# A change to a kernel

A Trainium2 kernel in Tile. Each change is traced through the code before it is run; then its result is given, and at the end why.

## The inputs

The reference program's inputs, by name, type and shape:

~~~text
x: float32 [16, 256, 2048]
ctx_4096: float32 [16, 256, 2048]
L0_xattn_Wq: float32 [512, 256]
L0_xattn_Wk: float32 [512, 256]
L0_xattn_Wv: float32 [512, 256]
L0_xattn_Wo: float32 [256, 512]
L0_xattn_bo: float32 [256]
L0_xattn_g: float32 [1, 256, 1]
L0_ffn_W_res: float32 [16, 2048]
L0_ffn_W_pre: float32 [4, 2048]
L0_ffn_W_post: float32 [4, 2048]
L0_ffn_H_res_base: float32 [4, 4]
L0_ffn_H_pre_base: float32 [4]
L0_ffn_H_post_base: float32 [4]
L0_ffn_gate: float32 [1]
L0_ffn_W_branch: float32 [512, 512]
~~~

## The kernel

This version passes the check below.

~~~python
import math
from contextlib import ExitStack
import concourse.bass as bass
import concourse.tile as tile
from concourse import bass_isa, mybir
from concourse.masks import make_identity
from concourse._compat import with_exitstack
F32 = mybir.dt.float32
F16 = mybir.dt.float16
BF16 = mybir.dt.bfloat16
I32 = mybir.dt.int32
AF = mybir.ActivationFunctionType
ALU = mybir.AluOpType
AX = mybir.AxisListType
PSUM = bass.MemoryType.PSUM
LN_EPS = 1e-05
RMS_EPS = 1.1920929e-07
SINK_ITERS = 50
KN = dict(HP=100, SP=3, GL=2, OL=3, AB=25, PR="QOKGXFCS", EH="V", MP=0, L2="S", XL=2, SL=0, SM="V", CO=1,
          TG="k:k q:q g:g po:o pt:o p1:m p2:m p3:m lg:m l2:m y:y", TB="k:1 q:1 g:1 o:2 m:1 y:1")
QB = 11
QSCALE = float(2**QB)
LNQ = QB * math.log(2.0)
EXPMASK = 0x7F800000
@with_exitstack
def kernel_body(ctx: ExitStack, tc: tile.TileContext, x, cx, wqT, wkT, wvT, woT, bo, gvec,
                          w24T, base24, gate, wb, out):
    nc = tc.nc
    V, S, G, T, D = nc.vector, nc.scalar, nc.gpsimd, nc.tensor, nc.sync
    NB, C, N = x.shape
    P = 128
    NC = C // P
    NJ = 2
    H = N // NJ
    NA = H // P
    HID = wqT.shape[1]
    NI = HID // P
    NH = 8
    DH = HID // NH
    NO = 24
    NS = 8
    cp = ctx.enter_context(tc.tile_pool(name="cp", bufs=1))
    sp = ctx.enter_context(tc.tile_pool(name="sp", bufs=1))
    pp = ctx.enter_context(tc.tile_pool(name="pp", bufs=1, space=PSUM))
    def st(shape, dt, tag, name, bufs):
        return sp.tile(shape, dt, tag=tag, name=name, bufs=bufs)
    def pt(shape, use, name):
        tag = TG[use]
        return pp.tile(shape, F32, tag=tag, name=name, bufs=TB[tag])
    TG = dict(e.split(":") for e in KN["TG"].split())
    TB = {a: int(n) for a, n in (e.split(":") for e in KN["TB"].split())}
    S.preload_act_table_set("natural_log_exp_and_others")
    ident = cp.tile([P, P], F32, tag="ident", name="ident")
    make_identity(nc, ident)
    sel = cp.tile([2 * NO, NO], F32, tag="sel", name="sel")
    D.dma_start(out=sel[0:NO, :], in_=ident[0:NO, 0:NO])
    D.dma_start(out=sel[NO:2 * NO, :], in_=ident[0:NO, 0:NO])
    wq = cp.tile([P, NC, HID], F32, tag="wq", name="wq")
    D.dma_start(out=wq, in_=wqT.rearrange("(c p) h -> p c h", p=P))
    wv = cp.tile([P, NC, HID], F32, tag="wv", name="wv")
    wo = cp.tile([P, NI, C], F32, tag="wo", name="wo")
    wkh = cp.tile([P, NC, HID], F16, tag="wkh", name="wkh")
    wkl = cp.tile([P, NC, HID], F16, tag="wkl", name="wkl")
    wbh = cp.tile([P, 4, HID], F16, tag="wbh", name="wbh")
    wbl = cp.tile([P, 4, HID], F16, tag="wbl", name="wbl")
    w24 = cp.tile([P, N // P, 2 * NO], F16, tag="w24", name="w24")
    bo8 = cp.tile([P, C], F32, tag="bo8", name="bo8")
    g16 = cp.tile([P, NC], F32, tag="g16", name="g16")
    bas = cp.tile([P, NO], F32, tag="bas", name="bas")
    gg = cp.tile([P, 1], F32, tag="gg", name="gg")
    og = cp.tile([P, 1], F32, tag="og", name="og")
    nhalf = cp.tile([P, 4], F32, tag="nhalf", name="nhalf")
    G.memset(nhalf, -0.5)
    zero4 = cp.tile([P, NA], F32, tag="zero4", name="zero4")
    G.memset(zero4, 0.0)
    ws = {}
    def pow2_scale(amax, expo, name, clamp=(2.0**-60, 2.0**60)):
        t = cp.tile([P, 3], F32, tag=name, name=name)
        V.tensor_scalar(t[:, 0:1], amax, clamp[0], clamp[1], ALU.max, ALU.min)
        V.tensor_single_scalar(t[:, 0:1].bitcast(I32), t[:, 0:1].bitcast(I32), EXPMASK, ALU.bitwise_and)
        V.tensor_scalar(t[:, 2:3], t[:, 0:1], float(2.0**-expo), None, ALU.mult)
        V.reciprocal(t[:, 1:2], t[:, 2:3])
        return t[:, 1:2], t[:, 2:3]
    def split_weight(src, parts, hi, lo, name, free):
        am = cp.tile([P, 2], F32, tag=name + "m", name=name + "m")
        V.tensor_reduce(am[:, 0:1], src, AX.XY, ALU.max, apply_absolute_value=True)
        G.partition_all_reduce(am[:, 1:2], am[:, 0:1], P, bass_isa.ReduceOp.max)
        s, inv = pow2_scale(am[:, 1:2], 11, name + "s")
        V.tensor_scalar(hi, src, s, None, ALU.mult)
        V.scalar_tensor_tensor(lo, src, s, hi, ALU.mult, ALU.subtract)
        ws[name] = inv
    wktmp = st([P, NC, HID], F32, "e32", "wktmp", 1)
    D.dma_start(out=wktmp, in_=wkT.rearrange("(c p) h -> p c h", p=P))
    split_weight(wktmp, NC, wkh, wkl, "wk", HID)
    def load_rest():
        D.dma_start(out=wv, in_=wvT.rearrange("(c p) h -> p c h", p=P))
        D.dma_start(out=wo, in_=woT.rearrange("(i p) o -> p i o", p=P))
        S.dma_start(out=bo8, in_=bo)
        S.dma_start(out=g16, in_=gvec.rearrange("(c p) -> p c", p=P))
        S.dma_start(out=bas, in_=base24)
        S.dma_start(out=gg, in_=gate)
        V.tensor_single_scalar(bo8, bo8, 0.125, ALU.mult)
        V.tensor_single_scalar(g16, g16, math.sqrt(C), ALU.mult)
        e = cp.tile([P, 4], F32, tag="sg", name="sg")
        V.tensor_scalar(e[:, 0:1], gg, -1.0, 80.0, ALU.mult, ALU.min)
        S.activation(e[:, 1:2], e[:, 0:1], AF.Exp)
        V.tensor_single_scalar(e[:, 2:3], e[:, 1:2], 1.0, ALU.add)
        V.reciprocal(gg, e[:, 2:3])
        V.tensor_mul(og, gg, e[:, 1:2])
        wbt = st([P, 2, HID], F32, "q32", "wbt0", 2)
        wbt2 = st([P, 2, HID], F32, "q32", "wbt1", 2)
        wr = wb.rearrange("(k p) h -> p k h", p=P)
        am = cp.tile([P, 4], F32, tag="wbm", name="wbm")
        for q, t in enumerate((wbt, wbt2)):
            D.dma_start(out=t, in_=wr[:, 2 * q:2 * q + 2, :])
            V.tensor_reduce(am[:, q:q + 1], t, AX.XY, ALU.max, apply_absolute_value=True)
        V.tensor_max(am[:, 2:3], am[:, 0:1], am[:, 1:2])
        G.partition_all_reduce(am[:, 3:4], am[:, 2:3], P, bass_isa.ReduceOp.max)
        s, inv = pow2_scale(am[:, 3:4], 11, "wbs")
        ws["wb"] = inv
        for q, t in enumerate((wbt, wbt2)):
            hi, lo = wbh[:, 2 * q:2 * q + 2, :], wbl[:, 2 * q:2 * q + 2, :]
            V.tensor_scalar(hi, t, s, None, ALU.mult)
            V.scalar_tensor_tensor(lo, t, s, hi, ALU.mult, ALU.subtract)
        wt = st([P, N // P, NO], F32, "q32", "w24t", 2)
        D.dma_start(out=wt, in_=w24T.rearrange("(a p) m -> p a m", p=P))
        split_weight(wt, N // P, w24[:, :, 0:NO], w24[:, :, NO:2 * NO], "w24", NO)
    cdiag = []
    for q in range(2):
        t = cp.tile([P, P], F32, tag=f"cdiag{q}", name=f"cdiag{q}")
        G.memset(t, 0.0)
        cdiag.append(t)
    B = [dict() for _ in range(NB)]
    def ctx_load(b, j):
        t = st([P, NC, H], F32, "c32", f"c32_{b}_{j}", 1)
        D.dma_start(out=t, in_=cx[b, :, j * H:(j + 1) * H].rearrange("(c p) n -> p c n", p=P))
        B[b][("c32", j)] = t
    def ctx_prep(b, j):
        t = B[b].pop(("c32", j))
        sm = st([P, 12], F32, "csm", f"csm_{b}_{j}", 4)
        ch = st([P, NC, 2, H], F16, "ch", f"ch_{b}_{j}", 2)
        S.activation(ch[:, :, 0, :], t, AF.Square, accum_out=sm[:, 0:1])
        G.partition_all_reduce(sm[:, 1:2], sm[:, 0:1], P, bass_isa.ReduceOp.add)
        V.tensor_scalar(sm[:, 2:3], sm[:, 1:2], 2.0**-60, 2.0**100, ALU.max, ALU.min)
        V.tensor_scalar(sm[:, 2:3].bitcast(I32), sm[:, 2:3].bitcast(I32), 1, EXPMASK,
                        ALU.logical_shift_right, ALU.bitwise_and)
        V.tensor_scalar(sm[:, 3:4], sm[:, 2:3], float(2.0**(127 - 64 - 9 - 4)), None, ALU.mult)
        V.reciprocal(sm[:, 4:5], sm[:, 3:4])
        V.tensor_mul(sm[:, 5:6], sm[:, 3:4], ws["wk"])
        ct = st([P, 2, NA, C], F16, "ct", f"ct_{b}_{j}", 2)
        for c in range(NC):
            S.activation(ch[:, c, 0, :], t[:, c, :], AF.Copy, scale=sm[:, 4:5])
            V.scalar_tensor_tensor(ch[:, c, 1, :], t[:, c, :], sm[:, 4:5], ch[:, c, 0, :], ALU.mult, ALU.subtract)
            D.dma_start_transpose(out=ct.rearrange("p h a c -> p (h a) c")[:, :, c * P:(c + 1) * P],
                                  in_=ch[:, c].rearrange("p h n -> p (h n)"))
        B[b][("ch", j)], B[b][("ct", j)], B[b][("csm", j)] = ch, ct, sm
    def k_step(b, i, j):
        ch, sm = B[b][("ch", j)], B[b][("csm", j)]
        ps = pt([P, H], "k", f"pk_{b}_{i}_{j}")
        hs = slice(i * P, (i + 1) * P)
        for q in range(H // 512):
            ns = slice(q * 512, (q + 1) * 512)
            n = 0
            for c in range(NC):
                for w, r in ((wkh, 0), (wkh, 1), (wkl, 0)):
                    T.matmul(ps[:, ns], lhsT=w[:, c, hs], rhs=ch[:, c, r, ns], start=(n == 0), stop=(n == 5))
                    n += 1
        if j == 0:
            kb = st([P, 12], F32, "kb", f"kb_{b}_{i}", 8)
            B[b][("kb", i)] = kb
        kb = B[b][("kb", i)]
        with tc.high_priority(KN["HP"]):
            V.tensor_reduce(kb[:, 4 + j:5 + j], ps, AX.X, ALU.max, negate=True)
            V.tensor_scalar(kb[:, j:j + 1], kb[:, 4 + j:5 + j], sm[:, 5:6], LNQ, ALU.mult, ALU.add)
            e = st([P, H], F32, "e32", f"e32_{b}_{i}_{j}", 1)
            S.activation(e, ps, AF.Exp, bias=kb[:, j:j + 1], scale=sm[:, 5:6], accum_out=kb[:, 2 + j:3 + j])
        eh = st([P, 2, H], F16, "eh", f"eh_{b}_{i}_{j}", 1)
        if KN["EH"] == "X":
            S.activation(eh[:, 0, :], ps, AF.Exp, bias=kb[:, j:j + 1], scale=sm[:, 5:6])
        elif KN["EH"] == "S":
            S.copy(eh[:, 0, :], e)
        else:
            V.tensor_copy(eh[:, 0, :], e)
        G.tensor_tensor(eh[:, 1, :], e, eh[:, 0, :], ALU.subtract)
        eT = st([P, 2 * NA, P], F16, "eT", f"eT_{b}_{i}_{j}", 2)
        D.dma_start_transpose(out=eT, in_=eh.rearrange("p h n -> p (h n)"))
        B[b][("eT", i, j)] = eT
    def g_step(b, i, j):
        eT, ct = B[b].pop(("eT", i, j)), B[b][("ct", j)]
        ps = pt([P, C], "g", f"pg_{b}_{i}_{j}")
        n = 0
        for a in range(NA):
            for w, r in ((0, 0), (0, 1), (1, 0)):
                T.matmul(ps, lhsT=eT[:, w * NA + a, :], rhs=ct[:, r, a, :],
                         start=(n == 0), stop=(n == 3 * NA - 1))
                n += 1
        with tc.high_priority(KN["HP"]):
            if j == 0:
                if i == 0:
                    B[b]["p32"] = st([P, NI, C], F32, "p32", f"p32_{b}", 1)
                    B[b]["pm"] = st([P, 12], F32, "pm", f"pm_{b}", 3)
                S.copy(B[b]["p32"][:, i, :], ps)
            else:
                row_end(b, i, ps)
    def row_end(b, i, ps):
        kb = B[b].pop(("kb", i))
        p32, pm = B[b]["p32"], B[b]["pm"]
        V.tensor_tensor(kb[:, 6:7], kb[:, 0:1], kb[:, 1:2], ALU.min)
        V.tensor_scalar(kb[:, 4:6], kb[:, 0:2], kb[:, 6:7], None, ALU.subtract)
        S.activation(kb[:, 7:9], kb[:, 4:6], AF.Exp, scale=-1.0)
        V.tensor_mul(kb[:, 9:10], kb[:, 7:8], kb[:, 2:3])
        V.scalar_tensor_tensor(kb[:, 9:10], kb[:, 8:9], kb[:, 3:4], kb[:, 9:10], ALU.mult, ALU.add)
        V.reciprocal(kb[:, 10:11], kb[:, 9:10])
        V.tensor_single_scalar(kb[:, 10:11], kb[:, 10:11], 0.125, ALU.mult)
        for j in range(NJ):
            V.tensor_scalar(kb[:, j:j + 1], kb[:, 7 + j:8 + j], B[b][("csm", j)][:, 3:4], kb[:, 10:11],
                            ALU.mult, ALU.mult)
        gs = st([P, C], F32, "r1", f"gs_{b}_{i}", 2)
        V.tensor_scalar(gs, p32[:, i, :], kb[:, 0:1], None, ALU.mult)
        V.scalar_tensor_tensor(gs, ps, kb[:, 1:2], gs, ALU.mult, ALU.add)
        p1 = pt([P, 512], "p1", f"p1_{b}_{i}")
        for c in range(NC):
            T.transpose(p1[:, c * P:(c + 1) * P], gs[:, c * P:(c + 1) * P], ident)
        gt = st([P, NC, P], F32, "r1", f"gt_{b}_{i}", 2)
        S.copy(gt.rearrange("p c h -> p (c h)"), p1[:, :C])
        p2 = pt([P, 512], "p2", f"p2_{b}_{i}")
        for c in range(NC):
            T.matmul(p2[:, :P], lhsT=wv[:, c, i * P:(i + 1) * P], rhs=gt[:, c, :], start=(c == 0), stop=(c == NC - 1))
        cd = cdiag[i % 2]
        for q in range(2):
            hs = slice(q * DH, (q + 1) * DH)
            V.tensor_copy(cd[hs, hs], p2[hs, hs])
        p3 = pt([P, 512], "p3", f"p3_{b}_{i}")
        T.matmul(p3[:, :C], lhsT=cd, rhs=wo[:, i, :], start=True, stop=True)
        V.tensor_tensor(p32[:, i, :], p3[:, :C], bo8, ALU.add)
        V.tensor_reduce(pm[:, i:i + 1], p32[:, i, :], AX.X, ALU.max, apply_absolute_value=True)
        if i == NI - 1:
            V.tensor_reduce(pm[:, 4:5], pm[:, 0:4], AX.X, ALU.max)
            G.partition_all_reduce(pm[:, 5:6], pm[:, 4:5], P, bass_isa.ReduceOp.max)
            V.tensor_scalar(pm[:, 6:7], pm[:, 5:6], 2.0**-50, 2.0**60, ALU.max, ALU.min)
            V.tensor_single_scalar(pm[:, 6:7].bitcast(I32), pm[:, 6:7].bitcast(I32), EXPMASK, ALU.bitwise_and)
            V.tensor_single_scalar(pm[:, 7:8], pm[:, 6:7], float(2.0**-11), ALU.mult)
            V.reciprocal(pm[:, 8:9], pm[:, 7:8])
            V.tensor_single_scalar(pm[:, 9:10], pm[:, 8:9], 1e-12 * QSCALE, ALU.mult)
            V.tensor_mul(pm[:, 10:11], pm[:, 9:10], pm[:, 9:10])
            ph = st([P, NI, C], F16, "ph", f"ph_{b}", 1)
            pl = st([P, NI, C], F16, "pl", f"pl_{b}", 1)
            S.activation(ph, p32, AF.Copy, scale=pm[:, 8:9])
            V.scalar_tensor_tensor(pl.rearrange("p i c -> p (i c)"), p32.rearrange("p i c -> p (i c)"),
                                   pm[:, 8:9], ph.rearrange("p i c -> p (i c)"), ALU.mult, ALU.subtract)
            B[b]["ph"], B[b]["pl"] = ph, pl
    def x_load(b):
        t = st([P, NC, N], F32, "x", f"x_{b}", 4)
        for c in range(NC):
            D.dma_start(out=t[:, c, :], in_=x[b, c * P:(c + 1) * P, :])
        B[b]["x"] = t
    def ln_stats(b, t, tag):
        sm = st([P, 16], F32, tag, f"{tag}_{b}", 4)
        for c in range(NC):
            bs = st([P, N // 512, 6], F32, "bns", f"bns_{tag}_{b}_{c}", 2)
            for q in range(N // 512):
                V.bn_stats(bs[:, q, :], t[:, c, q * 512:(q + 1) * 512])
            V.bn_aggr(sm[:, 2 * c:2 * c + 2], bs.rearrange("p q s -> p (q s)"))
        mv = sm[:, 0:4].rearrange("p (c s) -> p c s", s=2)
        V.tensor_single_scalar(sm[:, 4:6].unsqueeze(2), mv[:, :, 0:1], -1.0, ALU.mult)
        V.tensor_single_scalar(sm[:, 6:8].unsqueeze(2), mv[:, :, 1:2], LN_EPS, ALU.add)
        G.tensor_tensor(sm[:, 8:10], sm[:, 6:8], nhalf[:, 0:2], ALU.pow)
        return sm
    def ln_stats2(b):
        sm = st([P, 16], F32, "ln2", f"ln2_{b}", 4)
        t = B[b]["x"]
        V.tensor_reduce(sm[:, 4:6], B[b].pop("xs"), AX.X, ALU.add)
        V.tensor_single_scalar(sm[:, 4:6], sm[:, 4:6], -1.0 / N, ALU.mult)
        mv = sm[:, 0:4].rearrange("p (c s) -> p c s", s=2)
        V.tensor_single_scalar(mv[:, :, 0:1], sm[:, 4:6].unsqueeze(2), -1.0, ALU.mult)
        for c in range(NC):
            junk = st([P, 2 * H], BF16, "fh", f"jk_{b}_{c}", 1)
            S.activation(junk, t[:, c, :], AF.Square, bias=sm[:, 4 + c:5 + c], accum_out=sm[:, 6 + c:7 + c])
        V.tensor_single_scalar(mv[:, :, 1:2], sm[:, 6:8].unsqueeze(2), 1.0 / N, ALU.mult)
        V.tensor_single_scalar(sm[:, 6:8].unsqueeze(2), mv[:, :, 1:2], LN_EPS, ALU.add)
        G.tensor_tensor(sm[:, 8:10], sm[:, 6:8], nhalf[:, 0:2], ALU.pow)
        return sm
    def x_stats(b):
        B[b]["ln1"] = ln_stats(b, B[b]["x"], "ln1")
    def xh_step(b, q):
        t, sm = B[b]["x"], B[b]["ln1"]
        xh = st([P, NC, 256], F32, "xh", f"xh_{b}_{q}", 2)
        for c in range(NC):
            G.tensor_scalar(xh[:, c, :], t[:, c, q * 256:(q + 1) * 256], sm[:, 4 + c:5 + c], sm[:, 8 + c:9 + c],
                            ALU.add, ALU.mult)
        B[b][("xh", q)] = xh
    def q_step(b, s):
        xh = B[b].pop(("xh", s))
        q32 = st([P, 2, HID], F32, "q32", f"q32_{b}_{s}", 2)
        qs = st([P, 4, 2, NH], F32, "qs", f"qs_{b}_{s}", 4)
        for t in range(2):
            off = t * P
            ps = pt([P, HID], "q", f"pq_{b}_{s}_{t}")
            for c in range(NC):
                T.matmul(ps, lhsT=xh[:, c, off:off + P], rhs=wq[:, c, :], start=(c == 0), stop=(c == NC - 1))
            with tc.high_priority(KN["HP"]):
                V.tensor_reduce(qs[:, 0, t, :], ps.rearrange("p (h d) -> p h d", d=DH), AX.X, ALU.max, negate=True)
                for h in range(NH):
                    hs = slice(h * DH, (h + 1) * DH)
                    S.activation(q32[:, t, hs], ps[:, hs], AF.Exp, bias=qs[:, 0, t, h:h + 1],
                                 accum_out=qs[:, 1, t, h:h + 1])
        V.reciprocal(qs[:, 2], qs[:, 1])
        V.tensor_single_scalar(qs[:, 3], qs[:, 2], QSCALE, ALU.mult)
        qv = q32.rearrange("p t (h d) -> p (t h) d", d=DH)
        G.tensor_tensor(qv, qv, qs[:, 3].rearrange("p t h -> p (t h)").unsqueeze(2).to_broadcast([P, 2 * NH, DH]),
                        ALU.mult)
        qh = st([P, 2, 2, HID], F16, "qh", f"qh_{b}_{s}", 1)
        V.tensor_copy(qh[:, 0], q32)
        G.tensor_tensor(qh[:, 1], q32, qh[:, 0], ALU.subtract)
        qT = st([P, 2, 2, NI, P], F16, "qT", f"qT_{b}_{s}", 2)
        D.dma_start_transpose(out=qT.rearrange("p w t i n -> p (w t i) n"), in_=qh.rearrange("p w t n -> p (w t n)"))
        B[b][("qT", s)] = qT
    def o_step(b, s):
        qT, ph, pl, pm = B[b].pop(("qT", s)), B[b]["ph"], B[b]["pl"], B[b]["pm"]
        ps = pt([P, 2, C], "po", f"po_{b}_{s}")
        for t in range(2):
            n = 0
            for i in range(NI):
                for w, r in ((0, ph), (0, pl), (1, ph)):
                    T.matmul(ps[:, t, :], lhsT=qT[:, w, t, i, :], rhs=r[:, i, :],
                             start=(n == 0), stop=(n == 3 * NI - 1))
                    n += 1
        with tc.high_priority(KN["HP"]):
            om = st([P, 6], F32, "om", f"om_{b}_{s}", 4)
            ot = st([P, 2, C], F32, "ot", f"ot_{b}_{s}", 1)
            for t in range(2):
                S.activation(ot[:, t, :], ps[:, t, :], AF.Square, accum_out=om[:, t:t + 1])
            V.tensor_scalar(om[:, 2:4], om[:, 0:2], pm[:, 10:11], None, ALU.max)
            G.tensor_tensor(om[:, 4:6], om[:, 2:4], nhalf[:, 0:2], ALU.pow)
            for t in range(2):
                S.activation(ot[:, t, :], ps[:, t, :], AF.Copy, scale=om[:, 4 + t:5 + t])
            p2 = pt([P, NC, 2, P], "pt", f"pt_{b}_{s}")
            for c in range(NC):
                for t in range(2):
                    T.transpose(p2[:, c, t, :], ot[:, t, c * P:(c + 1) * P], ident)
            xt = B[b]["x"]
            for c in range(NC):
                xs = xt[:, c, s * 256:(s + 1) * 256]
                acc = {}
                if KN["L2"] == "S":
                    if (s, c) == (0, 0):
                        B[b]["xs"] = st([P, NC, NS], F32, "xs", f"xs_{b}", 4)
                    acc = dict(accum_out=B[b]["xs"][:, c, s:s + 1])
                V.scalar_tensor_tensor(xs, p2[:, c].rearrange("p t n -> p (t n)"), g16[:, c:c + 1], xs, ALU.mult, ALU.add,
                                       **acc)
    def f_norm(b):
        sm = ln_stats2(b) if KN["L2"] == "S" else ln_stats(b, B[b]["x"], "ln2")
        B[b]["ln2"] = sm
        V.tensor_mul(sm[:, 10:12], sm[:, 6:8], sm[:, 8:10])
        V.tensor_mul(sm[:, 12:14], sm[:, 8:10], sm[:, 8:10])
        V.tensor_mul(sm[:, 12:14].unsqueeze(2), sm[:, 12:14].unsqueeze(2),
                     sm[:, 0:4].rearrange("p (c s) -> p c s", s=2)[:, :, 1:2])
        V.tensor_single_scalar(sm[:, 12:14], sm[:, 12:14], RMS_EPS, ALU.add)
        G.tensor_tensor(sm[:, 14:16], sm[:, 12:14], nhalf[:, 0:2], ALU.pow)
        V.tensor_scalar(sm[:, 14:16], sm[:, 14:16], ws["w24"], None, ALU.mult)
        B[b]["lg"] = st([P, NC, NO], F32, "lg", f"lg_{b}", 3)
    def f_logit(b, c, j):
        xt, sm = B[b]["x"], B[b]["ln2"]
        xs = xt[:, c, j * H:(j + 1) * H]
        G.tensor_scalar(xs, xs, sm[:, 4 + c:5 + c], sm[:, 8 + c:9 + c], ALU.add, ALU.mult)
        yh = st([P, 2, H], F16, "fh", f"yh_{b}_{c}_{j}", 1)
        S.copy(yh[:, 0, :], xs)
        G.tensor_tensor(yh[:, 1, :], xs, yh[:, 0, :], ALU.subtract)
        yT = st([P, 2, NA, P], F16, "fT", f"yT_{b}_{c}_{j}", 1)
        D.dma_start_transpose(out=yT.rearrange("p h a t -> p (h a) t"), in_=yh.rearrange("p h n -> p (h n)"))
        if j == 0:
            B[b][("pl", c)] = pt([P, 512], "lg", f"plg_{b}_{c}")
        ps = B[b][("pl", c)]
        pv = ps[:2 * NO, 0:2 * P].rearrange("p (h t) -> p h t", h=2)
        for a in range(NA):
            T.matmul(pv, lhsT=w24[:, j * NA + a, :], rhs=yT[:, :, a, :],
                     start=(j == 0 and a == 0), stop=(j == NJ - 1 and a == NA - 1))
        if j == NJ - 1:
            B[b].pop(("pl", c))
            with tc.high_priority(KN["HP"]):
                l = st([2 * NO, 2, P], F32, "r1", f"l48_{b}_{c}", 2)
                S.copy(l, pv)
                p2 = pt([P, 512], "l2", f"pl2_{b}_{c}")
                for w in range(2):
                    T.matmul(p2[:, :NO], lhsT=l[:, w, :], rhs=sel, start=(w == 0), stop=(w == 1))
                V.scalar_tensor_tensor(B[b]["lg"][:, c, :], p2[:, :NO], sm[:, 14 + c:15 + c], bas, ALU.mult, ALU.add)
    skz = cp.tile([P, 2 * NC, 4, 4], F32, tag="skz", name="skz")
    skw = cp.tile([P, 2 * NC, 4, 4], F32, tag="skw", name="skw")
    sku = cp.tile([P, 6, 2 * NC, 4], F32, tag="sku", name="sku")
    def bc(ap):
        return ap.unsqueeze(3).to_broadcast([P, ap.shape[1], 4, 4])
    def br(ap):
        return ap.unsqueeze(2).to_broadcast([P, ap.shape[1], 4, 4])
    def lanes(b):
        return slice((b % 2) * NC, (b % 2) * NC + NC)
    def f_soft(b):
        lg, L = B[b]["lg"], lanes(b)
        t = st([P, NC, 2, 4], F32, "s8", f"s8_{b}", 4)
        m = st([P, 3, NC, 2], F32, "s2", f"s2_{b}", 2)
        lv = lg[:, :, 16:24].rearrange("p c (q k) -> p c q k", k=4)
        V.tensor_reduce(m[:, 0], lv, AX.X, ALU.max)
        V.tensor_tensor(t, lv, m[:, 0].unsqueeze(3).to_broadcast([P, NC, 2, 4]), ALU.subtract)
        S.activation(t, t, AF.Exp)
        V.tensor_reduce(m[:, 1], t, AX.X, ALU.add)
        V.reciprocal(m[:, 2], m[:, 1])
        V.tensor_tensor(t, t, m[:, 2].unsqueeze(3).to_broadcast([P, NC, 2, 4]), ALU.mult)
        B[b]["pp"] = t
        z, w, u = skz[:, L], skw[:, L], sku[:, :, L]
        V.tensor_single_scalar(z, lg[:, :, 0:16].rearrange("p c (i j) -> p c i j", j=4), 10.0, ALU.mult)
        for p in (0, 1):
            zv = z if p == 0 else z.rearrange("p c i j -> p c j i")
            wv_ = w if p == 0 else w.rearrange("p c i j -> p c j i")
            V.tensor_reduce(u[:, 0], zv, AX.X, ALU.max, negate=True)
            V.tensor_tensor(wv_, zv, bc(u[:, 0]), ALU.add)
            S.activation(w, w, AF.Exp)
            V.tensor_reduce(u[:, 1], wv_, AX.X, ALU.add)
            S.activation(u[:, 2], u[:, 1], AF.Ln)
            V.tensor_sub(u[:, 3], u[:, 0], u[:, 2])
            V.tensor_tensor(zv, zv, bc(u[:, 3]), ALU.add)
        S.activation(w, z, AF.Exp)
    def f_absorb(b):
        L = lanes(b)
        z, w, u = skz[:, L], skw[:, L], sku[:, :, L]
        S.activation(u[:, 2:4], u[:, 4:6], AF.Ln)
        V.tensor_tensor(z, z, bc(u[:, 2]), ALU.add)
        V.tensor_tensor(z, z, br(u[:, 3]), ALU.add)
        S.activation(w, z, AF.Exp)
    def f_sink(L, lo, hi):
        w, u = skw[:, L], sku[:, :, L]
        nt = L.stop - L.start
        for it in range(lo, hi):
            for row in (True, False):
                src = w if row else w.rearrange("p c i j -> p c j i")
                if it or not row:
                    s = st([P, nt, 4, 4], F32, "sx", "sx", 2)
                    SINK_MUL.tensor_tensor(s, src, br(u[:, 5 if row else 4]), ALU.mult)
                    src = s
                V.tensor_reduce(u[:, 1], src, AX.X, ALU.add)
                V.reciprocal(u[:, 4 if row else 5], u[:, 1])
    SINK_MUL = V if KN['SM'] == 'V' else G
    def f_coef(b):
        L = lanes(b)
        z, w, u = skz[:, L], skw[:, L], sku[:, :, L]
        a = st([P, NC, 4, 4], F32, "sa", f"sa_{b}", 2)
        h = st([P, 2, NC, 4], F32, "sh", f"sh_{b}", 2)
        V.tensor_tensor(a, w, bc(u[:, 4]), ALU.mult)
        V.tensor_tensor(a, a, br(u[:, 5]), ALU.mult)
        V.tensor_scalar(a, a, gg, None, ALU.mult)
        V.tensor_scalar(h[:, 0, :, 0], B[b]["ln2"][:, 10:12], og, None, ALU.add)
        dv = a.rearrange("p c i j -> p c (i j)")[:, :, 0:16:5]
        V.tensor_tensor(dv, dv, h[:, 0, :, 0:1].to_broadcast([P, NC, 4]), ALU.add)
        V.tensor_scalar(h[:, 1], B[b]["pp"][:, :, 1, :], ws["wb"], None, ALU.mult)
        B[b]["a"], B[b]["hp"] = a, h
    def f_pre(b, c):
        xt, pv = B[b]["x"], B[b]["pp"]
        xp = st([P, HID], F32, "stg", f"xp_{b}_{c}", 2)
        S.activation(xp, xt[:, c, 0:HID], AF.Copy, scale=pv[:, c, 0, 0:1])
        for k in range(1, 4):
            V.scalar_tensor_tensor(xp, xt[:, c, k * HID:(k + 1) * HID], pv[:, c, 0, k:k + 1], xp, ALU.mult, ALU.add)
        xq = st([P, 2, HID], F16, "xq", f"xq_{b}_{c}", 1)
        V.tensor_copy(xq[:, 0, :], xp)
        V.tensor_tensor(xq[:, 1, :], xp, xq[:, 0, :], ALU.subtract)
        xT = st([P, 2, 4, P], F16, "xT", f"xT_{b}_{c}", 1)
        D.dma_start_transpose(out=xT.rearrange("p w k t -> p (w k) t"), in_=xq.rearrange("p w n -> p (w n)"))
        ps = pt([P, HID], "y", f"py_{b}_{c}")
        n = 0
        for k in range(4):
            for w, r in ((0, wbh), (0, wbl), (1, wbh)):
                T.matmul(ps, lhsT=xT[:, w, k, :], rhs=r[:, k, :], start=(n == 0), stop=(n == 11))
                n += 1
        B[b][("y", c)] = ps
    def f_mix(b, c, i):
        xt, sm, a, hp = B[b]["x"], B[b]["ln2"], B[b]["a"], B[b]["hp"]
        o = st([P, HID], F32, "stg", f"stg_{b}_{c}_{i}", 2)
        S.activation(o, xt[:, c, 0:HID], AF.Identity, scale=a[:, c, i, 0:1], bias=sm[:, 2 * c:2 * c + 1])
        V.scalar_tensor_tensor(o, B[b][("y", c)], hp[:, 1, c, i:i + 1], o, ALU.mult, ALU.add)
        for k in range(1, 4):
            E = G if k == 3 and i < KN["MP"] else V
            E.scalar_tensor_tensor(o, xt[:, c, k * HID:(k + 1) * HID], a[:, c, i, k:k + 1], o, ALU.mult, ALU.add)
        D.dma_start(out=out[b, c * P:(c + 1) * P, i * HID:(i + 1) * HID], in_=o)
    GL = KN['GL']
    Q0 = NS + GL
    OL = KN['OL']
    F0 = Q0 + NS + OL
    H1 = KN['AB']
    H2 = SINK_ITERS - 1 - H1
    PS, PC, PO, PG, PK, PX, PQ, PF = (KN['PR'].index(z) for z in 'SCOGKXQF')
    ev = []
    def at(slot, prio, fn, *a):
        ev.append((slot, prio, len(ev), fn, a))
    for b in range(NB):
        t = b * NS
        for s in range(NS):
            at(t + s, PK, k_step, b, s % 4, s // 4)
            at(t + s + GL, PG, g_step, b, s % 4, s // 4)
            at(t + Q0 + s, PQ, q_step, b, s)
            at(t + Q0 + OL + s, PO, o_step, b, s)
            at(t + Q0 + s - 1, PX, xh_step, b, s)
        for j in range(NJ):
            at(max(t + 4 * j - 5, -1), PX, ctx_load, b, j)
            at(max(t + 4 * j - 3, -1), PX, ctx_prep, b, j)
        at(t + Q0 - KN['XL'], PX, x_load, b)
        at(t + Q0 - 2, PX, x_stats, b)
        t += F0
        at(t, PS, f_norm, b)
        for k in range(4):
            at(t + k // 2, PS, f_logit, b, k // 2, k % 2)
        at(t + 1, PS, f_soft, b)
        both, mine = slice(0, 2 * NC), lanes(b)
        lead = both if b else mine
        n = KN['SP']
        w = [H2 * k // n for k in range(n + 1)]
        if b:
            at(t + 1, PS, f_absorb, b - 1)
        for k in range(n):
            at(t + 2 + k, PS, f_sink, lead, w[k], w[k + 1])
        at(t + 1 + n, PS, f_sink, mine, H2, H1)
        if b == NB - 1:
            at(t + 2 + n, PS, f_absorb, b)
            at(t + 2 + n, PS, f_sink, mine, 0, H2)
            t -= 3
        t += NS + 1 + n
        at(t, PC, f_coef, b)
        for c in range(NC):
            at(t + c, PF, f_pre, b, c)
            for i in range(4):
                at(t + c + 1, PF, f_mix, b, c, i)
    at(0, PX, load_rest)
    for _, _, _, fn, a in sorted(ev, key=lambda e: e[:3]):
        fn(*a)
def _arrange(i):
    import numpy as np
    c = np.ascontiguousarray
    P = 128
    w24 = np.concatenate([i["L0_ffn_W_res"], i["L0_ffn_W_pre"], i["L0_ffn_W_post"]], axis=0)
    base = np.concatenate([np.asarray(i["L0_ffn_H_res_base"]).reshape(-1), i["L0_ffn_H_pre_base"],
                           i["L0_ffn_H_post_base"]])
    return {
        "x": c(i["x"]), "cx": c(i["ctx_4096"]),
        "wqT": c(np.asarray(i["L0_xattn_Wq"]).T), "wkT": c(np.asarray(i["L0_xattn_Wk"]).T),
        "wvT": c(np.asarray(i["L0_xattn_Wv"]).T), "woT": c(np.asarray(i["L0_xattn_Wo"]).T),
        "bo": c(np.broadcast_to(i["L0_xattn_bo"], (P, 256))), "gvec": c(np.asarray(i["L0_xattn_g"]).reshape(-1)),
        "w24T": c(w24.T), "base24": c(np.broadcast_to(base, (P, 24))),
        "gate": c(np.broadcast_to(i["L0_ffn_gate"], (P, 1))), "wb": c(i["L0_ffn_W_branch"]),
    }
def kernel(**inputs):
    import numpy as _np
    import concourse.bacc as _bacc
    import concourse.tile as _tile
    from concourse import mybir as _mybir
    from concourse.bass_utils import run_bass_kernel_spmd as _run
    nc = _bacc.Bacc("TRN2", target_bir_lowering=False, num_devices=1)
    arrays, args = {}, []
    for name, a in _arrange({k: _np.asarray(v) for k, v in inputs.items()}).items():
        arrays[f"in_{name}_dram"] = a
        args.append(nc.dram_tensor(f"in_{name}_dram", a.shape, _mybir.dt.from_np(a.dtype), kind="ExternalInput").ap())
    o = nc.dram_tensor("out_0_dram", inputs["x"].shape, F32, kind="ExternalOutput").ap()
    with _tile.TileContext(nc, schedule_with_timeline_sim=True) as tc:
        kernel_body(tc, *args, o)
    r = _run(nc, [arrays], core_ids=[0])
    return r.results[0]["out_0_dram"]
~~~

## The check

Each version is built for the chip and then run in the instruction-level simulator with its race detector on. The run must end, and the outputs must be finite and agree with the reference within bounds. A version can fail by a data race, a semaphore race, a deadlock, NaN or inf, wrong values, a read of memory that it has not written, or a refusal by the build. The simulator fills memory that was never written with NaN and refuses most reads of bytes that still belong to an earlier tile. Tile gives a tile its slot at its first write; tiles of one tag take their slots in the order in which the code first writes them, while other ready work may be reordered; a deadlock over slots is found when the kernel is built. The race detector takes semaphore waits and drains, with what follows from them, as order. Queue order serves between TensorE's matmuls and transposes, except in the row-tile case below; on another engine it does not order a compute instruction's write after an earlier compute instruction's read, whatever the distance. It also counts as data races, when nothing orders them, two engines on one PSUM bank and 32-partition quadrant, reads included; two matmuls from different row tiles of one tiling mode into one bank and quadrant; and two Pool instructions in which different Q7 cores both read or both write the same 16 partitions, the cores being counted from each operand's start partition. A wait on an engine's compute instruction covers its earlier compute instructions. Most reads of SBUF or PSUM bytes last written under another tensor's name are refused, padding included.

## Change 1, to the kernel above

~~~diff
--- before.py
+++ after.py
@@ -16,7 +16,8 @@
 LN_EPS = 1e-05
 RMS_EPS = 1.1920929e-07
 SINK_ITERS = 50
-KN = dict(HP=100, SP=3, GL=2, OL=3, AB=25, PR="QOKGXFCS", EH="V", MP=0, L2="S", XL=2, SL=0, SM="V", CO=1,
+KN = dict(HP=100, KS=1, GL=2, QO=10, QS=1, OL=3, XA=1, CL=5, CP=3, XL=2, XS=2, FO=1, FS=1, SO=0, SN=3, SS=1, MO=1, MP=0, MS=1, MI=0,
+          AB=25, PR="LQOKGXFCS", EH="S", MA=0, S2=1, L2="S", SM="V", XQ="fh", XT="fT", FB=1, FT=1, QN=3,
           TG="k:k q:q g:g po:o pt:o p1:m p2:m p3:m lg:m l2:m y:y", TB="k:1 q:1 g:1 o:2 m:1 y:1")
 QB = 11
 QSCALE = float(2**QB)
@@ -71,8 +72,6 @@
     og = cp.tile([P, 1], F32, tag="og", name="og")
     nhalf = cp.tile([P, 4], F32, tag="nhalf", name="nhalf")
     G.memset(nhalf, -0.5)
-    zero4 = cp.tile([P, NA], F32, tag="zero4", name="zero4")
-    G.memset(zero4, 0.0)
     ws = {}
     def pow2_scale(amax, expo, name, clamp=(2.0**-60, 2.0**60)):
         t = cp.tile([P, 3], F32, tag=name, name=name)
@@ -107,8 +106,8 @@
         V.tensor_single_scalar(e[:, 2:3], e[:, 1:2], 1.0, ALU.add)
         V.reciprocal(gg, e[:, 2:3])
         V.tensor_mul(og, gg, e[:, 1:2])
-        wbt = st([P, 2, HID], F32, "q32", "wbt0", 2)
-        wbt2 = st([P, 2, HID], F32, "q32", "wbt1", 2)
+        wbt = st([P, 2, HID], F32, "e32", "wbt0", 1)
+        wbt2 = st([P, 2, HID], F32, "c32", "wbt1", 1)
         wr = wb.rearrange("(k p) h -> p k h", p=P)
         am = cp.tile([P, 4], F32, tag="wbm", name="wbm")
         for q, t in enumerate((wbt, wbt2)):
@@ -122,7 +121,7 @@
             hi, lo = wbh[:, 2 * q:2 * q + 2, :], wbl[:, 2 * q:2 * q + 2, :]
             V.tensor_scalar(hi, t, s, None, ALU.mult)
             V.scalar_tensor_tensor(lo, t, s, hi, ALU.mult, ALU.subtract)
-        wt = st([P, N // P, NO], F32, "q32", "w24t", 2)
+        wt = st([P, N // P, NO], F32, "e32", "w24t", 1)
         D.dma_start(out=wt, in_=w24T.rearrange("(a p) m -> p a m", p=P))
         split_weight(wt, N // P, w24[:, :, 0:NO], w24[:, :, NO:2 * NO], "w24", NO)
     cdiag = []
@@ -274,7 +273,7 @@
         mv = sm[:, 0:4].rearrange("p (c s) -> p c s", s=2)
         V.tensor_single_scalar(mv[:, :, 0:1], sm[:, 4:6].unsqueeze(2), -1.0, ALU.mult)
         for c in range(NC):
-            junk = st([P, 2 * H], BF16, "fh", f"jk_{b}_{c}", 1)
+            junk = st([P, 2 * H], BF16, "fh", f"jk_{b}_{c}", KN["FB"])
             S.activation(junk, t[:, c, :], AF.Square, bias=sm[:, 4 + c:5 + c], accum_out=sm[:, 6 + c:7 + c])
         V.tensor_single_scalar(mv[:, :, 1:2], sm[:, 6:8].unsqueeze(2), 1.0 / N, ALU.mult)
         V.tensor_single_scalar(sm[:, 6:8].unsqueeze(2), mv[:, :, 1:2], LN_EPS, ALU.add)
@@ -291,27 +290,25 @@
         B[b][("xh", q)] = xh
     def q_step(b, s):
         xh = B[b].pop(("xh", s))
-        q32 = st([P, 2, HID], F32, "q32", f"q32_{b}_{s}", 2)
-        qs = st([P, 4, 2, NH], F32, "qs", f"qs_{b}_{s}", 4)
+        qh = st([P, 2, 2, HID], F16, "qh", f"qh_{b}_{s}", 1)
         for t in range(2):
+            q32 = st([P, HID], F32, "q32", f"q32_{b}_{s}_{t}", KN["QN"])
+            qs = st([P, 4, NH], F32, "qs", f"qs_{b}_{s}_{t}", 8)
             off = t * P
             ps = pt([P, HID], "q", f"pq_{b}_{s}_{t}")
             for c in range(NC):
                 T.matmul(ps, lhsT=xh[:, c, off:off + P], rhs=wq[:, c, :], start=(c == 0), stop=(c == NC - 1))
             with tc.high_priority(KN["HP"]):
-                V.tensor_reduce(qs[:, 0, t, :], ps.rearrange("p (h d) -> p h d", d=DH), AX.X, ALU.max, negate=True)
+                V.tensor_reduce(qs[:, 0, :], ps.rearrange("p (h d) -> p h d", d=DH), AX.X, ALU.max, negate=True)
                 for h in range(NH):
                     hs = slice(h * DH, (h + 1) * DH)
-                    S.activation(q32[:, t, hs], ps[:, hs], AF.Exp, bias=qs[:, 0, t, h:h + 1],
-                                 accum_out=qs[:, 1, t, h:h + 1])
-        V.reciprocal(qs[:, 2], qs[:, 1])
-        V.tensor_single_scalar(qs[:, 3], qs[:, 2], QSCALE, ALU.mult)
-        qv = q32.rearrange("p t (h d) -> p (t h) d", d=DH)
-        G.tensor_tensor(qv, qv, qs[:, 3].rearrange("p t h -> p (t h)").unsqueeze(2).to_broadcast([P, 2 * NH, DH]),
-                        ALU.mult)
-        qh = st([P, 2, 2, HID], F16, "qh", f"qh_{b}_{s}", 1)
-        V.tensor_copy(qh[:, 0], q32)
-        G.tensor_tensor(qh[:, 1], q32, qh[:, 0], ALU.subtract)
+                    S.activation(q32[:, hs], ps[:, hs], AF.Exp, bias=qs[:, 0, h:h + 1], accum_out=qs[:, 1, h:h + 1])
+            V.reciprocal(qs[:, 2], qs[:, 1])
+            V.tensor_single_scalar(qs[:, 3], qs[:, 2], QSCALE, ALU.mult)
+            qv = q32.rearrange("p (h d) -> p h d", d=DH)
+            G.tensor_tensor(qv, qv, qs[:, 3].unsqueeze(2).to_broadcast([P, NH, DH]), ALU.mult)
+            V.tensor_copy(qh[:, 0, t, :], q32)
+            G.tensor_tensor(qh[:, 1, t, :], q32, qh[:, 0, t, :], ALU.subtract)
         qT = st([P, 2, 2, NI, P], F16, "qT", f"qT_{b}_{s}", 2)
         D.dma_start_transpose(out=qT.rearrange("p w t i n -> p (w t i) n"), in_=qh.rearrange("p w t n -> p (w t n)"))
         B[b][("qT", s)] = qT
@@ -358,15 +355,15 @@
         V.tensor_single_scalar(sm[:, 12:14], sm[:, 12:14], RMS_EPS, ALU.add)
         G.tensor_tensor(sm[:, 14:16], sm[:, 12:14], nhalf[:, 0:2], ALU.pow)
         V.tensor_scalar(sm[:, 14:16], sm[:, 14:16], ws["w24"], None, ALU.mult)
-        B[b]["lg"] = st([P, NC, NO], F32, "lg", f"lg_{b}", 3)
+        B[b]["lg"] = st([P, NC, NO], F32, "lg", f"lg_{b}", 2)
     def f_logit(b, c, j):
         xt, sm = B[b]["x"], B[b]["ln2"]
         xs = xt[:, c, j * H:(j + 1) * H]
         G.tensor_scalar(xs, xs, sm[:, 4 + c:5 + c], sm[:, 8 + c:9 + c], ALU.add, ALU.mult)
-        yh = st([P, 2, H], F16, "fh", f"yh_{b}_{c}_{j}", 1)
+        yh = st([P, 2, H], F16, "fh", f"yh_{b}_{c}_{j}", KN["FB"])
         S.copy(yh[:, 0, :], xs)
         G.tensor_tensor(yh[:, 1, :], xs, yh[:, 0, :], ALU.subtract)
-        yT = st([P, 2, NA, P], F16, "fT", f"yT_{b}_{c}_{j}", 1)
+        yT = st([P, 2, NA, P], F16, "fT", f"yT_{b}_{c}_{j}", KN["FT"])
         D.dma_start_transpose(out=yT.rearrange("p h a t -> p (h a) t"), in_=yh.rearrange("p h n -> p (h n)"))
         if j == 0:
             B[b][("pl", c)] = pt([P, 512], "lg", f"plg_{b}_{c}")
@@ -457,10 +454,10 @@
         S.activation(xp, xt[:, c, 0:HID], AF.Copy, scale=pv[:, c, 0, 0:1])
         for k in range(1, 4):
             V.scalar_tensor_tensor(xp, xt[:, c, k * HID:(k + 1) * HID], pv[:, c, 0, k:k + 1], xp, ALU.mult, ALU.add)
-        xq = st([P, 2, HID], F16, "xq", f"xq_{b}_{c}", 1)
+        xq = st([P, 2, HID], F16, KN["XQ"], f"xq_{b}_{c}", KN["FB"])
         V.tensor_copy(xq[:, 0, :], xp)
         V.tensor_tensor(xq[:, 1, :], xp, xq[:, 0, :], ALU.subtract)
-        xT = st([P, 2, 4, P], F16, "xT", f"xT_{b}_{c}", 1)
+        xT = st([P, 2, 4, P], F16, KN["XT"], f"xT_{b}_{c}", KN["FT"])
         D.dma_start_transpose(out=xT.rearrange("p w k t -> p (w k) t"), in_=xq.rearrange("p w n -> p (w n)"))
         ps = pt([P, HID], "y", f"py_{b}_{c}")
         n = 0
@@ -472,59 +469,66 @@
     def f_mix(b, c, i):
         xt, sm, a, hp = B[b]["x"], B[b]["ln2"], B[b]["a"], B[b]["hp"]
         o = st([P, HID], F32, "stg", f"stg_{b}_{c}_{i}", 2)
-        S.activation(o, xt[:, c, 0:HID], AF.Identity, scale=a[:, c, i, 0:1], bias=sm[:, 2 * c:2 * c + 1])
+        xv = xt[:, c, :].rearrange("p (k n) -> p k n", k=4)
+        S.activation(o, xv[:, 0], AF.Identity, scale=a[:, c, i, 0:1], bias=sm[:, 2 * c:2 * c + 1])
         V.scalar_tensor_tensor(o, B[b][("y", c)], hp[:, 1, c, i:i + 1], o, ALU.mult, ALU.add)
-        for k in range(1, 4):
-            E = G if k == 3 and i < KN["MP"] else V
-            E.scalar_tensor_tensor(o, xt[:, c, k * HID:(k + 1) * HID], a[:, c, i, k:k + 1], o, ALU.mult, ALU.add)
+        if i < KN["MA"]:
+            o2 = st([P, HID], F32, "stg2", f"stg2_{b}_{c}_{i}", KN["S2"])
+            S.activation(o2, xv[:, 1], AF.Copy, scale=a[:, c, i, 1:2])
+            for k in (2, 3):
+                V.scalar_tensor_tensor(o2, xv[:, k], a[:, c, i, k:k + 1], o2, ALU.mult, ALU.add)
+            G.tensor_tensor(o, o, o2, ALU.add)
+        else:
+            for k in range(1, 4):
+                V.scalar_tensor_tensor(o, xv[:, k], a[:, c, i, k:k + 1], o, ALU.mult, ALU.add)
         D.dma_start(out=out[b, c * P:(c + 1) * P, i * HID:(i + 1) * HID], in_=o)
-    GL = KN['GL']
-    Q0 = NS + GL
-    OL = KN['OL']
-    F0 = Q0 + NS + OL
-    H1 = KN['AB']
+    K = KN
+    H1 = K["AB"]
     H2 = SINK_ITERS - 1 - H1
-    PS, PC, PO, PG, PK, PX, PQ, PF = (KN['PR'].index(z) for z in 'SCOGKXQF')
+    PS, PL, PC, PO, PG, PK, PX, PQ, PF = (K["PR"].index(z) for z in "SLCOGKXQF")
     ev = []
     def at(slot, prio, fn, *a):
         ev.append((slot, prio, len(ev), fn, a))
     for b in range(NB):
         t = b * NS
+        q0 = t + K["QO"]
         for s in range(NS):
-            at(t + s, PK, k_step, b, s % 4, s // 4)
-            at(t + s + GL, PG, g_step, b, s % 4, s // 4)
-            at(t + Q0 + s, PQ, q_step, b, s)
-            at(t + Q0 + OL + s, PO, o_step, b, s)
-            at(t + Q0 + s - 1, PX, xh_step, b, s)
+            at(t + s * K["KS"], PK, k_step, b, s % 4, s // 4)
+            at(t + s * K["KS"] + K["GL"], PG, g_step, b, s % 4, s // 4)
+            at(q0 + s * K["QS"], PQ, q_step, b, s)
+            at(q0 + s * K["QS"] + K["OL"], PO, o_step, b, s)
+            at(q0 + s * K["QS"] - K["XA"], PX, xh_step, b, s)
         for j in range(NJ):
-            at(max(t + 4 * j - 5, -1), PX, ctx_load, b, j)
-            at(max(t + 4 * j - 3, -1), PX, ctx_prep, b, j)
-        at(t + Q0 - KN['XL'], PX, x_load, b)
-        at(t + Q0 - 2, PX, x_stats, b)
-        t += F0
-        at(t, PS, f_norm, b)
+            at(max(t + 4 * j - K["CL"], -1), PX, ctx_load, b, j)
+            at(max(t + 4 * j - K["CP"], -1), PX, ctx_prep, b, j)
+        at(q0 - K["XL"], PX, x_load, b)
+        at(q0 - K["XS"], PX, x_stats, b)
+        f0 = q0 + (NS - 1) * K["QS"] + K["OL"] + K["FO"]
+        at(f0, PL, f_norm, b)
         for k in range(4):
-            at(t + k // 2, PS, f_logit, b, k // 2, k % 2)
-        at(t + 1, PS, f_soft, b)
+            at(f0 + k // 2 * K["FS"], PL, f_logit, b, k // 2, k % 2)
+        s0 = f0 + K["FS"] + K["SO"]
+        at(s0, PS, f_soft, b)
         both, mine = slice(0, 2 * NC), lanes(b)
         lead = both if b else mine
-        n = KN['SP']
+        n = K["SN"]
         w = [H2 * k // n for k in range(n + 1)]
         if b:
-            at(t + 1, PS, f_absorb, b - 1)
+            at(s0, PS, f_absorb, b - 1)
         for k in range(n):
-            at(t + 2 + k, PS, f_sink, lead, w[k], w[k + 1])
-        at(t + 1 + n, PS, f_sink, mine, H2, H1)
+            at(s0 + k * K["SS"], PS, f_sink, lead, w[k], w[k + 1])
+        s1 = s0 + n * K["SS"]
+        at(s1, PS, f_sink, mine, H2, H1)
+        m0 = s1 + K["MO"] + NS
         if b == NB - 1:
-            at(t + 2 + n, PS, f_absorb, b)
-            at(t + 2 + n, PS, f_sink, mine, 0, H2)
-            t -= 3
-        t += NS + 1 + n
-        at(t, PC, f_coef, b)
-        for c in range(NC):
-            at(t + c, PF, f_pre, b, c)
+            at(s1, PS, f_absorb, b)
+            at(s1, PS, f_sink, mine, 0, H2)
+            m0 = s1 + 1
+        at(m0 - 0.01, PC, f_coef, b)
+        for c in range(NC):
+            at(m0 - K["MP"] + c * K["MS"], PF, f_pre, b, c)
             for i in range(4):
-                at(t + c + 1, PF, f_mix, b, c, i)
+                at(m0 + c * K["MS"] + i * K["MI"], PF, f_mix, b, c, i)
     at(0, PX, load_rest)
     for _, _, _, fn, a in sorted(ev, key=lambda e: e[:3]):
         fn(*a)
~~~

### Trace

1. Hunks in order. `KN` gains schedule knobs, loses `SP`, `SL` and `CO`, sets `EH="S"`, and `PR` becomes "LQOKGXFCS". `zero4` goes. `wbt`, `wbt2` and `wt` leave tag `q32` for `e32`, `c32` and `e32`, one buffer each. `junk` and `yh` take `FB=1`. `q_step` works per half t: `q32` is [P,HID] with 3 buffers, `qs` is [P,4,NH] with 8. `lg` drops from 3 buffers to 2. `yT` takes `FT=1`. `xq` and `xT` move into tags `fh` and `fT`. `f_mix` reads `xv` and gets a branch for `i < MA`. The event table is rewritten.

2. Names. The remaining reads of `KN` are HP, EH, L2, FB, QN, FT, XQ, XT, MA, S2, TG, TB, SM and the schedule letters, all present, with no repeated keyword. `zero4` has no reader. `PR` contains each of the nine letters in "SLCOGKXQF": L=0, Q=1, O=2, K=3, G=4, X=5, F=6, C=7, S=8.

3. Geometry: NS=8 steps of 256 give N=2048, so H=1024, NA=8. With HID=512, NI=4 and DH=64. In bytes per partition, `e` is 4096 and `wbt` is 2·512·4=4096; `wt` is 16·24·4=1536. `c32` is 8192 against 4096 for `wbt2`. Each fits its tag.

4. Start-up order. Slot -1 holds `ctx_load(0,0)`, `ctx_prep(0,0)`, `ctx_load(0,1)` (4-5=-1). Slot 0 holds `k_step(0,0,0)` (priority 3), then `load_rest` (5). `ctx_prep(0,1)` is at 4-3=1. So `wbt2`, in the single `c32` slot, is first written in code while `c32_0_1` still awaits its readers. Is this a slot cycle?

5. The chain: the `wbt2` DMA needs the release of `c32_0_1`, which needs `ctx_prep(0,1)`. That function needs `t`, `csm` (4 buffers), `ch` (2, only one taken), `ct` (2, only one taken), and `ws["wk"]`, which is computed before slot -1. None comes from `load_rest`.
   Meanwhile `wbt` holds `e32` until `V.scalar_tensor_tensor(lo, t, s, hi, ...)`, which needs the maximum over `wbt2`. That blocks `wt` and then `e32_0_1_0` of `k_step(0,1,0)`. `ctx_prep(0,1)` uses neither `e32` nor PSUM tag `k`, so the dependency graph has no loop.

6. Does the later work get past the blocked DMA? The check says other ready work may be reordered. Both `ctx_prep(0,1)`'s Pool reduction and its transposes on D are ready without the blocked instructions. The graph closes only if the scheduler takes them first, which its ready-work rule allows. The same pattern stands elsewhere: `ph_{b+1}` is first written at t+17 while `o_step(b,7)` reads `ph_b` at t+20, with one buffer. After `wbt2`, `c32_1_0` comes at slot 3, so tag order is consistent.

7. `e32` order: `wktmp`, `e32_0_0_0`, `wbt`, `wt`, `e32_0_1_0`. `e32_0_0_0` is released by `S.copy(eh[:, 0, :], e)` and the Pool subtraction, both of step (0,0,0). `S.copy` from fp32 SBUF to fp16 SBUF is legal. No loop.

8. `q_step`, half t=0: 2 matmuls into `q`, reduction to `qs[:, 0, :]` [P,8], eight Exp calls fill all 512 columns of `q32` and all of `qs[:, 1]`. Then row 2 and row 3 are written. The product takes `qs[:, 3].unsqueeze(2)` broadcast to [P,8,64], matching `qv`. `qh[:, 0, t, :]` and `qh[:, 1, t, :]` are written for t=0 and t=1, so all four quarters exist before the transpose. The layout w,t,n is the one `o_step` indexes. `qh` has one buffer, and its first write for s+1 waits only for the transpose of s.
   The Pool operations read `q32`, `qs` and `qh` in SBUF; none touches PSUM. Every operand starts at partition 0, so each core stays on its own 16 partitions.

9. Shared tags `fh` and `fT`. `xq` is 2·512·2=2048 bytes within 4096, `xT` likewise. `xq[:, 0]` and `xq[:, 1]` are both written before `xq.rearrange` is read, so no padding or older tile is read. Each of `junk`, `yh`, `xq` is finished within its own call. `yT` ends with its matmuls and `xT` with the `y` matmuls. Could `xT` be held by `y`? The `y` slot waits for the previous `f_mix`, which uses `stg`, `a`, `hp` and `x`, not `fT` or `fh`. Closed.

10. F timing: f0 = t+10+7+3+1 = t+21. The last `o_step` is at t+20, so `x` and `xs` are complete for `f_norm`. At t+21 and t+22 come the `f_logit` pairs, j=0 and j=1 adjacent, so the single `m` bank held by `plg` has no `row_end` between. At t+22 `f_logit` (0) precedes `row_end` of b+2 (4). `f_soft` is at s0=t+22 with priority 8, after the last `lg` write. `lg` lives two slots against a period of 8, so two buffers suffice.

11. Sinkhorn counts: H1=25, H2=49-25=24, w=[0,8,16,24]. At s0 the sequence numbers give `f_soft(b)`, `f_absorb(b-1)`, `f_sink(lead,0,8)`. Then s0+1, s0+2, and s1=s0+3 does iteration 24 of `mine`. Batch b receives 25, is absorbed at s0+8, gets 24 more by s0+10, and `f_coef(b)` is at s0+11.99. `f_soft(b+2)` overwrites those lanes at s0+16. Total 49 plus the initial log pass, as before.
    Last batch: at s1 `mine` 24, `f_absorb(b)`, then 0 to 24, and `f_coef` at s0+3.99. `f_coef(b-1)` falls on the same slot after both its lead sinks. Good.

12. Mix: `f_pre(b,c)` and `f_mix(b,c,·)` share slot m0+c and priority, and `f_pre` has the lower sequence number. So `py` is written before it is read, and one `y` bank suffices, also when the last two batches share slots: pre, four mixes, pre, four mixes. `xv[:, k]` equals the former slice. `MA=0` leaves `o2` unused.

13. Lifetimes: `x` is loaded at t+8 and last read at t+35; `x_load(b+4)` is at t+40, four buffers. `sa` and `sh` have two buffers against two slots of use. PSUM stays 2+1+1+2+1+1=8 banks. SBUF shrinks: `q32` by 2048, `xq` and `xT` by 4096 together, `lg` and `zero4` slightly; `qs` stays 1024.

14. Weighing: no operand rule, unwritten read or value change appears. The riskiest new access is the `wbt2` DMA into the occupied `c32` slot ahead of `ctx_prep(0,1)`. It is closed by `ch` and `ct` having 2 buffers and by ready work being reorderable. A slot deadlock at build is the leftover risk; a pass is expected.

Verdict before the run: it passes the check (chance of passing: 84 in 100).

### Result

The version passed the check.

## Why change 1 passed

A near version deadlocked:

~~~text
DeadlockException: Deadlock detected!
Tile x_4_6365 (needed by I-6366, InstDMACopy from kernel.py::254) is waiting for a slot of tag 'x' of pool 'sp' (bufs=4); all of that tag's slots are held by x_0_670, x_1_1699, x_2_3167, x_3_4711.
Tile p1_2_0_2663 (needed by I-2664, InstMatmult from kernel.py::222) is waiting for a slot of tag 'm' of pool 'pp' (bufs=1); all of that tag's slots are held by plg_0_1_2514.
Tile ct_3_1_3429 (needed by I-3432, InstDmaTransposeAnt from kernel.py::153) is waiting for a slot of tag 'ct' of pool 'sp' (bufs=2); all of that tag's slots are held by ct_2_1_1897, ct_3_0_2481.
[cut]
~~~

From that version to this one:

~~~diff
--- before.py
+++ after.py
@@ -17,5 +17,5 @@
 RMS_EPS = 1.1920929e-07
 SINK_ITERS = 50
-KN = dict(HP=100, KS=1, GL=2, QO=10, QS=1, OL=3, XA=1, CL=5, CP=3, XL=2, XS=2, FO=1, FS=0.5, SO=0, SN=3, SS=1, MO=1, MP=0, MS=1, MI=0,
+KN = dict(HP=100, KS=1, GL=2, QO=10, QS=1, OL=3, XA=1, CL=5, CP=3, XL=2, XS=2, FO=1, FS=1, SO=0, SN=3, SS=1, MO=1, MP=0, MS=1, MI=0,
           AB=25, PR="LQOKGXFCS", EH="S", MA=0, S2=1, L2="S", SM="V", XQ="fh", XT="fT", FB=1, FT=1, QN=3,
           TG="k:k q:q g:g po:o pt:o p1:m p2:m p3:m lg:m l2:m y:y", TB="k:1 q:1 g:1 o:2 m:1 y:1")
@@ -507,6 +507,6 @@
         at(f0, PL, f_norm, b)
         for k in range(4):
-            at(f0 + k * K["FS"], PL, f_logit, b, k // 2, k % 2)
-        s0 = f0 + 3 * K["FS"] + K["SO"]
+            at(f0 + k // 2 * K["FS"], PL, f_logit, b, k // 2, k % 2)
+        s0 = f0 + K["FS"] + K["SO"]
         at(s0, PS, f_soft, b)
         both, mine = slice(0, 2 * NC), lanes(b)
~~~

The fragile place is PSUM tag `m`, one slot shared by `lg`, `l2`, `p1`, `p2` and `p3`. `plg_b_c` opens at `j == 0` and is read only after the `j == 1` matmuls. Printed, `at(f0 + k // 2 * K["FS"], PL, f_logit, ...)` puts both halves in one slot at priority 0, so no event falls between them.

In the near version `FS=0.5` with `f0 + k * K["FS"]` opens `plg_0_1` at slot 22 and finishes it at 22.5. `g_step(2, 0, 1)` runs at 16+4+2 = 22 and calls `row_end`, whose `p1_2_0` is first written in code between the halves. The message shows it: `p1_2_0` waits for tag `m`, held by `plg_0_1_2514`.

By the code, the likely closing edge is tag `r1`. `gt_2_0` stands before `l48_0_1` in code order and needs `p1_2_0`, while the read that frees `plg_0_1` is `S.copy(l, pv)` into `l48_0_1`. The waits on `x` and `ct` are likely downstream.

The deciding rule is the check's: tiles of one tag are first written in code order, and Tile finds the slot cycle while building. The original kernel's `at(t + k // 2, PS, f_logit, ...)` paired the halves likewise.

On a chip. No chip run of this version is shown, and a pass in the simulator leaves that open.

The trace in hindsight. The forecast was right. Step 10 decided it: the `f_logit` pairs are adjacent, "so the single `m` bank held by `plg` has no `row_end` between", and at t+22 `f_logit` has priority 0 against 4 for `g_step`. It did not follow the `r1` order that makes an interleaving fatal. One count is off: step 11 puts `f_coef(b-1)` after "both its lead sinks", but with `SN=3` there are three, at s0, s0+1 and s0+2; the order it relies on still holds. Step 14 ranked the `wbt2` load into `c32` as riskiest; the pass settles that the build schedules past it, which step 6 rested on the rule that other ready work may be reordered. The near run failed at step 10's place instead.

To carry over. When a change moves events between slots, list for each single-buffer PSUM tag every event between a tile's first write and its last read; a tile of the same tag first written there can deadlock, above all if the closing read also needs a slot of an SBUF tag both paths share.
